# A change to a kernel

A Trainium2 kernel in raw Bass. Each change is traced through the code before it is run; then its result is given, and at the end why.

## The inputs

From the reference program:

~~~python
kernel_name = 'mk_perceiver_d2_seqx_r8_4eccc6'
~~~

The reference program's inputs, by name, type and shape:

~~~text
x: float32 [8, 32, 256]
ctx_2048: float32 [8, 512, 256]
mask_BxS2_bk0: bool [8, 512]
L0_attn_norm_w: float32 [256]
L0_attn_norm_b: float32 [256]
L0_attn_x_proj_w: float32 [256, 256]
L0_attn_dt_proj_w: float32 [256, 128]
L0_attn_dt_proj_b: float32 [256]
L0_attn_A_log: float32 [256, 64]
L0_attn_D_param: float32 [256]
L0_attn_out_proj_w: float32 [256, 256]
L0_ffn_gate_w: float32 [256, 64]
L0_ffn_bias: float32 [64]
L0_ffn_w_gate: float32 [64, 256, 96]
L0_ffn_w_up: float32 [64, 256, 96]
L0_ffn_w_down: float32 [64, 96, 256]
L0_ffn_ws_gate: float32 [256, 96]
L0_ffn_ws_up: float32 [256, 96]
L0_ffn_ws_down: float32 [96, 256]
L1_xattn_Wq: float32 [256, 256]
L1_xattn_bq: float32 [256]
L1_xattn_Wkv: float32 [256, 512]
L1_xattn_bkv: float32 [512]
L1_xattn_Wp: float32 [256, 256]
L1_xattn_bp: float32 [256]
L1_attn_W_in: float32 [1024, 256]
L1_attn_conv_w: float32 [512, 1, 4]
L1_attn_conv_b: float32 [512]
L1_attn_W_out: float32 [256, 512]
L1_attn_W_mlp1: float32 [1024, 256]
L1_attn_W_mlp2: float32 [256, 1024]
L1_ffn_gate_weight: float32 [16, 256]
L1_ffn_w_gate: float32 [16, 256, 176]
L1_ffn_w_up: float32 [16, 256, 176]
L1_ffn_w_down: float32 [16, 176, 256]
L1_ffn_ws_gate: float32 [256, 352]
L1_ffn_ws_up: float32 [256, 352]
L1_ffn_ws_down: float32 [352, 256]
~~~

## The kernel

This version passes the check below. Parts that the changes do not touch are left out, as marked.

~~~python
import concourse.bass as bass
from concourse import mybir
from contextlib import ExitStack
F32 = mybir.dt.float32
BF16 = mybir.dt.bfloat16
F16 = mybir.dt.float16
I32 = mybir.dt.int32
ALU = mybir.AluOpType
ACT = mybir.ActivationFunctionType
AX = mybir.AxisListType
ds = bass.ds
P = 128
B, L, D = 8, 32, 256
T = B * L
TC = T // P
KC = D // P
S = 512
NK = B * S
NKC = NK // P
# ... lines 20 to 40 left out
H, HD = 16, 16
# ... lines 42 to 44 left out
class Steps:
    def __init__(self, eng, sem):
        self.eng, self.sem, self.n = eng, sem, 0
    def __call__(self, ins):
        self.n += 1
        ins.then_inc(self.sem, 1)
        self.eng.wait_ge(self.sem, self.n)
class LayerNorm:
# ... lines 53 to 61 left out
    def vector(self, dve, step, out, in_, done=None, each=None):
# ... lines 63 to 69 left out
        nc.vector.tensor_scalar(self.ve[:, :], self.mv[:, :, 1], LN_EPS, None, ALU.add).then_inc(self.var_ready, 1)
# ... lines 71 to 102 left out
    def sb(name, shape, dt=F32):
        return ctx.enter_context(nc.sbuf_tensor(name, shape, dt))
    def banks(name):
        return ctx.enter_context(nc.psum_tensor(name, [P, 8, 512], F32))
    def sem(name):
        return ctx.enter_context(nc.semaphore(name))
# ... lines 109 to 115 left out
    g["before"] = sb("before_bf16", [P, P], BF16)
# ... lines 117 to 123 left out
def xattn0_stage(nc, d, g):
    ctx, sb, banks, sem = scope(nc)
    x, ident, identb = g["x"], g["ident"], g["identb"]
    with ctx:
# ... lines 128 to 141 left out
        ps = banks("a_psum")
# ... lines 143 to 150 left out
        scores_ready = sem("a_scores_ready")
# ... lines 152 to 159 left out
        with nc.Block() as block:
# ... lines 161 to 187 left out
            def _(dve):
# ... lines 189 to 195 left out
                for t in range(TC):
                    dve.wait_ge(scores_ready, t + 1)
# ... lines 198 to 210 left out
            def _(act):
                ln.scalar(act)
                act.wait_ge(xnT_psum, 1)
                nc.scalar.activation(xnT[:, :, :], ps[:, 7, :].rearrange("p (k t) -> p k t", k=KC),
                                     ACT.Copy).then_inc(xnT_ready, 1)
# ... lines 216 to 219 left out
                for t in range(TC):
                    act.wait_ge(expT_psum, t + 1)
                    nc.scalar.activation(exT[:, t, :, :], ps[:, 2 + t, :].rearrange("p (c q) -> p c q", q=P),
                                         ACT.Copy).then_inc(expT_ready, 1)
            @block.tensor
            def _(pe):
# ... lines 226 to 229 left out
                for t in range(TC):
# ... lines 231 to 236 left out
                    last.then_inc(scores_ready, 1)
# ... lines 238 to 252 left out
def scan_stage(nc, d, g):
    ctx, sb, banks, sem = scope(nc)
# ... lines 255 to 260 left out
    with ctx:
# ... lines 262 to 283 left out
        ps = banks("b_psum")
# ... lines 285 to 334 left out
        def diagonal(eng, done, t, lo, hi):
            axes = [P, hi - lo, P]
            eng.tensor_tensor(bdiag[t][:, lo:hi, :], ident[:, :].unsqueeze(1).to_broadcast(axes),
                              bc[:, t, lo:hi].unsqueeze(2).to_broadcast(axes), ALU.mult).then_inc(done, 1)
        with nc.Block() as block:
# ... lines 340 to 371 left out
            def _(dve):
# ... lines 373 to 393 left out
                nc.vector.tensor_scalar(sp_u[:, :, :], sp_e[:, :, :], 1.0, None, ALU.add).then_inc(spu_ready, 1)
# ... lines 395 to 406 left out
                nc.vector.tensor_tensor(dtT[:, :, :], sp_z[:, :, :], sp_e[:, :, :], ALU.add).then_inc(dt_ready, 1)
# ... lines 408 to 413 left out
                def scan(c, n, m, s, more):
# ... lines 415 to 417 left out
                    nc.vector.tensor_tensor_scan(h[s][:, :], dA[s % 2][:, :], ps[:, 2 * (s % 2):2 * (s % 2) + 2, :]
                                                 .rearrange("p a b -> p (a b)"), 0.0, ALU.mult, ALU.add).then_inc(h_ready, 1)
                def pair(c, n, m, s):
                    dve.wait_ge(hc_ready, m + 1)
                    hv = h[s][:, :].rearrange("p (t n q) -> p t n q", t=TC, n=NT)
                    nc.vector.tensor_tensor(hv[:, :, 0:NT // 2], hv[:, :, 0:NT // 2], hv[:, :, NT // 2:NT],
                                            ALU.add).then_inc(pair_ready, 1)
# ... lines 425 to 444 left out
            def _(act):
# ... lines 446 to 452 left out
                for k in range(DCH):
                    astep(nc.scalar.activation(sp_l[:, k, :], ps[:, 4, k * T:(k + 1) * T], ACT.Abs,
                                               bias=cols[:, 2, k:k + 1]))
                for k in range(DCH):
                    nc.scalar.activation(sp_e[:, k, :], sp_l[:, k, :], ACT.Exp, scale=-1.0).then_inc(spe_ready, 1)
# ... lines 458 to 461 left out
                for t in range(TC):
                    with act.Fori(EDGES[3], EDGES[4]) as n:
                        nc.scalar.activation(bdiag[t][:, ds(n, 1), :], ident[:, :].unsqueeze(1), ACT.Copy,
                                             scale=bc[:, t, ds(n, 1)]).then_inc(act_diag_ready, 1)
                act.wait_ge(dt_ready, 1)
                act.wait_ge(edges_ready, 2)
                def decay(c, n, m, s, more):
# ... lines 469 to 471 left out
                    for j in range(NT):
                        nc.scalar.activation(out[:, :, j, :, 1:L], src, ACT.Exp,
                                             scale=A[:, c, ds(n * NT + j, 1)]).then_inc(dA_ready, 1)
# ... lines 475 to 597 left out
def route1_logits(nc, dve, step, r, sem_max):
    dve.wait_ge(r.logits_ready, 1)
    step(nc.vector.tensor_reduce(r.nmax[:, :], r.logits_psum, AX.X, ALU.max, negate=True))
    step(nc.vector.tensor_tensor(r.scores[:, :, :], r.logits_psum,
                                 r.nmax[:, :].unsqueeze(2).to_broadcast([P, TC, E1]), ALU.add))
    nc.vector.tensor_copy(r.logit[:, :, :], r.scores[:, :, :]).then_inc(sem_max, 1)
def route1(nc, dve, step, r, sem_exp, g):
    dve.wait_ge(sem_exp, 1)
    step(nc.vector.tensor_reduce(r.sum[:, :], r.scores[:, :, :], AX.X, ALU.add))
    step(nc.vector.reciprocal(r.sum[:, :], r.sum[:, :]))
    step(nc.vector.tensor_tensor(r.ext[:, :, 0:E1], r.scores[:, :, :],
                                 r.sum[:, :].unsqueeze(2).to_broadcast([P, TC, E1]), ALU.mult))
# ... lines 610 to 616 left out
def moe_stage(nc, d, g, moe):
    ctx, sb, banks, sem = scope(nc)
    x, ident = g["x"], g["ident"]
    nm = moe.name
# ... lines 621 to 625 left out
    with ctx:
# ... lines 627 to 634 left out
        r.scores = sb(nm + "_scores", [P, TC, experts])
# ... lines 636 to 644 left out
        if first:
            r.bias = sb(nm + "_bias", [P, E0])
# ... lines 647 to 658 left out
        ps = banks(nm + "_psum")
# ... lines 660 to 686 left out
        def half_steps(eng, body):
            rounds = moe.groups // UN
            with eng.Fori(0, rounds - 1) as i:
                for s in range(UN):
                    for t in range(TC):
                        body(i * UN + s, s, t, i * (2 * UN) + (2 + 2 * s + t), i, False)
            for s in range(UN):
                grp = (rounds - 1) * UN + s
                for t in range(TC):
                    body(grp, s, t, 2 + 2 * grp + t, rounds - 1, s == UN - 1)
        with nc.Block() as block:
            @block.sync
            def _(sp):
                sp.dma_start(gate_w[:, :, :], d[f"gate{nm}"]).then_inc(small_in, 16)
                if first:
                    sp.dma_start(r.bias[:, :], d["bias0"]).then_inc(small_in, 16)
                    for s in range(2, UN):
                        sp.dma_start(slots[s], d["w0"][s]).then_inc(g["w0_in"][s], 16)
                    with sp.Fori(0, moe.groups // UN - 1) as i:
                        for s in range(UN):
                            sp.wait_ge(down_done, i * (2 * UN) + (4 + 2 * s))
                            sp.dma_start(slots[s].unsqueeze(1), d["w0"][ds(i * UN + (UN + s), 1), :, :]
# ... lines 709 to 717 left out
            def _(dve):
# ... lines 719 to 733 left out
                def weigh(grp, s, t, q, i, end):
# ... lines 735 to 738 left out
                    wv = r.w[:, t, ds(grp * moe.per, moe.per)].unsqueeze(2).to_broadcast([P, moe.per, W // moe.per])
# ... lines 740 to 744 left out
                for t in range(TC):
                    step(nc.vector.tensor_tensor(x[:, t, :], x[:, t, :], ACC[t], ALU.add))
            @block.scalar
            def _(act):
                ln.scalar(act)
                act.wait_ge(xnT_psum, 1)
                nc.scalar.activation(xnT[:, :, :], ps[:, 6, :].rearrange("p (k t) -> p k t", k=KC),
                                     ACT.Copy).then_inc(xnT_ready, 1)
                if first:
                    act.wait_ge(r.logits_ready, 1)
                    nc.scalar.activation(r.scores[:, :, :], r.logits_psum, ACT.Sigmoid).then_inc(score_ready, 1)
                else:
                    act.preload_act_table(ACT.Exp)
                    act.wait_ge(max_ready, 1)
                    nc.scalar.activation(r.scores[:, :, :], r.logit[:, :, :], ACT.Exp).then_inc(score_ready, 1)
# ... lines 760 to 763 left out
                def copy_aT(t, q, rows):
# ... lines 765 to 767 left out
                    if full:
                        last = nc.scalar.activation(aT[t][:, 0:len(full), :], av[:, 0:len(full), :], ACT.Copy)
                    if len(full) < len(rows):
                        c, k = rows[-1]
                        last = nc.scalar.activation(aT[t][0:k, c, :], av[0:k, c, :], ACT.Copy)
# ... lines 773 to 786 left out
            def _(pe):
# ... lines 788 to 803 left out
                def turn(t, q, rows):
                    pe.wait_ge(a_ready, q + 1)
                    for c, k in rows:
                        last = nc.tensor.transpose(AT[t][0:k, c * P:(c + 1) * P], a[t][:, c * P:c * P + k], ident[:, :])
                    last.then_inc(aT_psum, 1)
# ... lines 809 to 814 left out
                def weights(grp, s):
                    if first:
                        return moe.parts(slots[s], W)
                    return [v.rearrange("p o k f -> p (o k) f") for v in (
                        g["w1"][:, ds(grp, 1), 0:KC * W].rearrange("p o (k f) -> p o k f", k=KC),
                        g["w1"][:, ds(grp, 1), KC * W:2 * KC * W].rearrange("p o (k f) -> p o k f", k=KC),
                        g["w1"][:, ds(grp, 1), 2 * KC * W:].rearrange("p o (k f) -> p o k f", k=DC))]
# ... lines 822 to 831 left out
                for t in range(TC):
                    turn(t, t, rc_shared)
# ... lines 834 to 837 left out
                if first:
                    pe.wait_ge(sel_ready, 1)
                    for t in range(TC):
                        if t:
                            nc.tensor.matmul(r.count_psum[:, t, :], g["onesb"][:, :], r.selb[:, 0, :], start=True, stop=False)
                        last = nc.tensor.matmul(r.count_psum[:, t, :], g["before"][:, :], r.selb[:, t, :],
                                                start=(t == 0), stop=True)
                    last.then_inc(count_ready, 1)
                def half(grp, s, t, q, i, end):
                    turn(t, q, rc)
# ... lines 848 to 855 left out
def layer1_memory(nc, d, g, sb, sem):
    g["v"] = sb("v", [P, NKC, D])
# ... lines 858 to 866 left out
PRODUCTS = ((0, 0), (0, 1), (0, 2), (1, 0), (1, 1), (2, 0))
QROWS = len(PRODUCTS) * HD
def quantize_queries(nc, step, src, scaled, out, rest, s, rs, absmax, qs, done):
    f3, i3, q3, r3 = (a[:, :, :].rearrange("p t (h e) -> p (t h) e", e=HD) for a in (src, scaled, out, rest))
    axes = [P, TC * H, HD]
    step(nc.vector.tensor_reduce(absmax, f3, AX.X, ALU.max, apply_absolute_value=True))
    step(nc.vector.tensor_scalar(s, absmax, 1.0 / 127.0, 1e-8, ALU.mult, ALU.max))
    step(nc.vector.reciprocal(rs, s))
    step(nc.vector.tensor_tensor(i3, f3, rs.unsqueeze(2).to_broadcast(axes), ALU.mult))
    step(nc.vector.tensor_scalar(i3, i3, ROUND, ROUND, ALU.add, ALU.subtract))
    step(nc.vector.tensor_tensor(q3, i3, s.unsqueeze(2).to_broadcast(axes), ALU.mult))
    def columns(part):
        return [qs[:, :, :, j * HD:(j + 1) * HD].rearrange("p t h e -> p (t h) e")
# ... lines 880 to 889 left out
def kv_stage(nc, d, g):
    ctx, sb, banks, sem = scope(nc)
    x, ident, identb = g["x"], g["ident"], g["identb"]
    STEPS = NKC // KPS
    KEYS = KPS * P
    with ctx:
# ... lines 896 to 919 left out
        ps = banks("k_psum")
# ... lines 921 to 944 left out
        def all_steps(eng, body):
            for s in range(2):
                body(s, s, 0, True)
            with eng.Fori(1, STEPS // 2 - 1) as i:
                for s in range(2):
                    body(i * 2 + s, s, i, True)
            for s in range(2):
                body(STEPS - 2 + s, s, STEPS // 2 - 1, False)
# ... lines 953 to 956 left out
        with nc.Block() as block:
            @block.sync
            def _(sp):
# ... lines 960 to 964 left out
                def load(m, s, i, more):
                    if more:
                        ahead = m * KEYS + 2 * KEYS
                        if not isinstance(m, int):
                            ahead = sp.snap(ahead)
                        sp.wait_ge(kv_psum, m + 1)
                        sp.dma_start(cT[s][:, :, :], d["ctxT"][:, :, ds(ahead, KEYS)]).then_inc(cT_in[s], 16)
                all_steps(sp, load)
            @block.vector
            def _(dve):
# ... lines 975 to 979 left out
                step(nc.vector.tensor_scalar(bq[:, :], bq[:, :], HD ** -0.5, None, ALU.mult))
                dve.wait_ge(q_psum, 1)
                step(nc.vector.scalar_tensor_tensor(qf[:, :, :], ps[:, 5, :].rearrange("p (t c) -> p t c", t=TC), HD ** -0.5,
                                                    bq[:, :].unsqueeze(1).to_broadcast([P, TC, D]), ALU.mult, ALU.add))
# ... lines 984 to 990 left out
                def quantize_keys(m, s, i, more):
                    step.n = m * CH + lead
                    k4 = psum_kv(s, 0).rearrange("p c (h e) -> p c h e", e=HD)
                    i3 = ki[:, :, :].rearrange("p c (h e) -> p (c h) e", e=HD)
                    i4 = ki[:, :, :].rearrange("p c (h e) -> p c h e", e=HD)
# ... lines 996 to 998 left out
                    step(nc.vector.tensor_reduce(am4, k4, AX.X, ALU.max, apply_absolute_value=True))
                    step(nc.vector.tensor_scalar(sc[:, :], am[:, :], 1.0 / 127.0, 1e-8, ALU.mult, ALU.max))
                    step(nc.vector.reciprocal(rs[:, :], sc[:, :]))
                    nc.vector.tensor_tensor(i4, k4, rs4.unsqueeze(3).to_broadcast([P, KPS, H, HD]), ALU.mult).then_inc(k_read, 1)
                    dve.wait_ge(k_read, m + 3)
                    step(nc.vector.tensor_scalar(i3, i3, ROUND, ROUND, ALU.add, ALU.subtract))
                    dve.wait_ge(rest_ready, m + 1)
                    nc.vector.tensor_tensor(kq[s][:, :, :].rearrange("p c (h e) -> p (c h) e", e=HD), i3,
                                            sc[:, :].unsqueeze(2).to_broadcast([P, KPS * H, HD]), ALU.mult).then_inc(kq_ready, 1)
                    if isinstance(m, int) and m == STEPS - 1:
# ... lines 1009 to 1020 left out
                    step(nc.vector.tensor_reduce(vstep[:, :], v[:, ds(m * KPS, KPS), :].rearrange("p c n -> p n c"), AX.X,
# ... lines 1022 to 1028 left out
            def _(pool):
# ... lines 1030 to 1036 left out
                def split(m, s, i, more):
                    if isinstance(m, int) and m == STEPS - 1:
# ... lines 1039 to 1045 left out
            def _(act):
# ... lines 1047 to 1049 left out
                nc.scalar.activation(bias_part[0][:, :], bkv[:, :], ACT.Copy).then_inc(bias_ready, 1)
                for q in range(1, K_PARTS):
                    act.wait_ge(bias_ready, 1 + 2 * q)
                    nc.scalar.activation(bias_part[q][:, :], bias_rest[q - 1][:, :], ACT.Copy).then_inc(bias_ready, 1)
                    if q == 1:
                        act.wait_ge(xnT_psum, 1)
                        nc.scalar.activation(xnT[:, :, :], ps[:, 4, :].rearrange("p (k t) -> p k t", k=KC),
                                             ACT.Copy).then_inc(xnT_ready, 1)
                act.wait_ge(bias_ready, 2 * K_PARTS)
                for q in range(K_PARTS):
                    row = slice(32 * q, 32 * q + 1)
                    nc.scalar.activation(bias_rows[row, :], bias_part[q][row, :], ACT.Copy).then_inc(bias_ready, 1)
                act.preload_act_table(ACT.Copy)
                act.sem_inc(kT_ready, 2)
                act.sem_inc(v_read, 2)
                def copy_values(m, s):
                    act.wait_ge(kv_psum, m + 1)
                    nc.scalar.activation(v[:, ds(m * KPS, KPS), :], psum_kv(s, 1), ACT.Copy).then_inc(v_read, 1)
                def copy_turned(m, s, i):
                    act.wait_ge(kT_psum, m + 3)
                    act.wait_ge(kT_stored[s], i * 16 + 16)
                    nc.scalar.activation(kT[s][:, :, :], psT[s], ACT.Copy).then_inc(kT_ready, 1)
                def store(m, s):
                    act.wait_ge(kT_ready, m + 3)
                    act.dma_start(g["kT_store"][:, :, ds(m * KEYS, KEYS)], kT[s][:, :, :]).then_inc(kT_stored[s], 16)
                def split(m, s, i, more):
                    act.wait_ge(kq_ready, m + 1)
                    act.wait_ge(kT_psum, m + 1)
                    nc.scalar.activation(parts[s][:, 0], kq[s][:, :, :], ACT.Copy).then_inc(part0_ready, 1)
                    if more or s == 0:
                        copy_values(m + 1, 1 - s)
                    before = not (isinstance(m, int) and m == 0)
                    final = isinstance(m, int) and m == STEPS - 1
                    if before and not final:
                        copy_turned(m - 1, 1 - s, i - 1 + s)
                    act.wait_ge(rest_ready, m + 3)
                    nc.scalar.activation(parts[s][:, 1], rest[s][:, :, :], ACT.Copy).then_inc(part1_ready, 1)
                    if before:
# ... lines 1088 to 1095 left out
            def _(pe):
# ... lines 1097 to 1120 left out
                def turn(m, s, i, more):
                    if more:
                        project(m + 2, s, i + 1)
                    else:
                        pe.wait_ge(k_read, STEPS + 1)
                        keep_warm(nc, g, ps[:, 0, :], 12 if s == 0 else 6)
                    pe.wait_ge(part2_ready, m + 1)
                    pe.wait_ge(kT_ready, m + 1)
                    for q in range(K_PARTS):
                        for k in range(KC):
                            for j in range(KPS):
                                last = nc.tensor.transpose(psT[s][:, q * KC + k, j * P:(j + 1) * P],
                                                           parts[s][:, q, j, k * P:(k + 1) * P], identb[:, :])
                    last.then_inc(kT_psum, 1)
# ... lines 1135 to 1137 left out
                all_steps(pe, turn)
LOG255 = 5.541263545158426
HALF_ULP_ONE = 1024.0
def xattn1_stage(nc, d, g):
    ctx, sb, banks, sem = scope(nc)
    x, ident, identb = g["x"], g["ident"], g["identb"]
    QT = 4
    QUARTER = NK // QT
    CPQ = QUARTER // P
# ... lines 1147 to 1155 stand in the diff
        spent = g["w0_early"][:, :, :].rearrange("p s f -> p (s f)")
        qs = g["qs"]
        qT = sb("d_qT", [P, H, T], BF16)
        kst = [sb(f"d_kst{s}", [QROWS, NK], BF16) for s in range(2)]
        ident16 = sb("d_ident_f16", [P, P], F16)
        nm = sb("d_nmax", [P, TC, H, QT])
        zp = sb("d_zpart", [P, TC, H, QT])
        mm = sb("d_mm", [P, TC, H])
        mb = sb("d_mm_log255", [P, TC, H])
        rz = sb("d_rz", [P, TC, H])
        dm = sb("d_dm", [P, TC, H, QT])
# ... lines 1167 to 1185 stand in the diff
        ident_ready = sem("d_ident_ready")
        qT_psum = sem("d_qT_psum")
        qTa_ready = sem("d_qTa_ready")
        qTv_ready = sem("d_qTv_ready")
        scores_ready = sem("d_scores_ready")
        nm_ready = sem("d_nm_ready")
        mm_ready = sem("d_mm_ready")
        mb_ready = sem("d_mb_ready")
        e_ready = sem("d_e_ready")
# ... lines 1195 to 1200 stand in the diff
        vall_ready = sem("d_vall_ready")
        rsv_ready = sem("d_rsv_ready")
        vhf_ready = sem("d_vhf_ready")
        vh_ready = sem("d_vh_ready")
        o_ready = sem("d_o_ready")
        dm_ready = sem("d_dm_ready")
        de_ready = sem("d_de_ready")
        o_scaled = sem("d_o_scaled")
        oT_psum = sem("d_oT_psum")
# ... lines 1210 to 1228 stand in the diff
                for s in range(2):
                    sp.wait_ge(g["kT_stored"][s], 16 * (NKC // KPS // 2 + 1))
                parts = d["kT_scratch"].rearrange("(q c) n -> q c n", q=K_PARTS)
                def load_keys(row, s):
                    for j, (_, pk) in enumerate(PRODUCTS):
                        sp.dma_start(kst[s][j * HD:(j + 1) * HD, :], parts[pk, ds(row, HD), :]).then_inc(k_in[s], 16)
                for s in range(2):
                    load_keys(s * HD, s)
# ... lines 1237 to 1252 stand in the diff
                    if m >= 2:
                        pool.wait_ge(vh_ready, m - 1)
                    nc.gpsimd.tensor_tensor(vhf[s][:, :, :], g["v"][:, :, cols],
                                            rsv[:, cols].unsqueeze(1).to_broadcast([P, NKC, HD]), ALU.mult).then_inc(vhf_ready, 1)
                def round_head(m, s):
                    scale_values(m, s)
                    for j in range(APH):
# ... lines 1260 to 1268 stand in the diff
            @block.vector
            def _(dve):
                step = Steps(dve, chain)
                nc.vector.tensor_copy(ident16[:, :], identb[:, :]).then_inc(ident_ready, 1)
                for b in (1, 3):
                    dve.wait_ge(qT_psum, b + 1)
# ... lines 1275 to 1319 stand in the diff
                dve.wait_ge(de_ready, 1)
                dve.wait_ge(e_ready, APH * H)
                step(nc.vector.tensor_tensor(zp[:, :, :, :], zp[:, :, :, :], dm[:, :, :, :], ALU.mult))
                step(nc.vector.tensor_reduce(rz[:, :, :], zp[:, :, :, :], AX.X, ALU.add))
                step(nc.vector.tensor_scalar(rz[:, :, :], rz[:, :, :], 255.0, None, ALU.mult))
                step(nc.vector.reciprocal(rz[:, :, :], rz[:, :, :]))
                dve.wait_ge(o_ready, H)
                o4 = o[:, :, :].rearrange("p t (h e) -> p t h e", e=HD)
                step(nc.vector.tensor_tensor(o4, o4, rz[:, :, :].unsqueeze(3).to_broadcast([P, TC, H, HD]), ALU.mult))
                nc.vector.tensor_tensor(o[:, :, :], o[:, :, :], sv[:, :].unsqueeze(1).to_broadcast([P, TC, D]),
                                        ALU.mult).then_inc(o_scaled, 1)
                dve.wait_ge(w_in, 32)
                step(nc.vector.tensor_tensor(x[:, :, :], x[:, :, :], bp[:, :].unsqueeze(1).to_broadcast([P, TC, D]), ALU.add))
                dve.wait_ge(out_psum, 1)
                step(nc.vector.tensor_tensor(x[:, :, :], x[:, :, :], ps[:, 1, :].rearrange("p (t c) -> p t c", t=TC), ALU.add))
            @block.scalar
            def _(act):
                act.preload_act_table(ACT.Exp)
                for b in (0, 2):
                    act.wait_ge(qT_psum, b + 1)
# ... lines 1340 to 1369 stand in the diff
                act.wait_ge(oT_psum, 1)
                nc.scalar.activation(oT[:, :, :], ps[:, 0, :].rearrange("p (k t) -> p k t", k=KC),
                                     ACT.Copy).then_inc(oT_ready, 1)
            @block.tensor
            def _(pe):
                for hd in range(H):
                    for t in range(TC):
                        q = hd * TC + t
                        last = nc.tensor.transpose(flatb[0:QROWS, q * P:(q + 1) * P], qs[:, t, hd, 0:QROWS], identb[:, :])
                    if hd % HPB == HPB - 1:
                        last.then_inc(qT_psum, 1)
# ... lines 1381 to 1433 stand in the diff
                transpose_tokens(nc, ps[:, 0, :], o, ident).then_inc(oT_psum, 1)
                keep_warm(nc, g, ps[:, 2, :], 2)
                pe.wait_ge(oT_ready, 1)
                for t in range(TC):
                    for k in range(KC):
                        last = nc.tensor.matmul(ps[:, 1, t * D:(t + 1) * D], oT[:, k, t * P:(t + 1) * P], wp[:, k, :],
                                                start=(k == 0), stop=(k == KC - 1))
                last.then_inc(out_psum, 1)
def rms_norm(nc, dve, step, out, in_, ss, root_ready, count, done):
    dve.wait_ge(root_ready, count)
    step(nc.vector.tensor_scalar(ss[:, :, 1], ss[:, :, 1], 1e-12, None, ALU.max))
    step(nc.vector.reciprocal(ss[:, :, 1], ss[:, :, 1]))
    step(nc.vector.tensor_scalar(ss[:, :, 1], ss[:, :, 1], D ** 0.5, None, ALU.mult))
    nc.vector.tensor_tensor(out[:, :, :], in_[:, :, :], ss[:, :, 1:2].to_broadcast([P, TC, D]), ALU.mult).then_inc(done, 1)
def conv_stage(nc, d, g):
    ctx, sb, banks, sem = scope(nc)
# ... lines 1450 to 1452 left out
    with ctx:
# ... lines 1454 to 1470 left out
        ps = banks("e_psum")
# ... lines 1472 to 1491 left out
        with nc.Block() as block:
# ... lines 1493 to 1500 left out
            def _(dve):
# ... lines 1502 to 1509 left out
                for c in range(EC):
                    dve.wait_ge(xz_psum, c // 2 + 1)
                    step(nc.vector.tensor_scalar(xc[:, c, :], xz(c), conv[:, c, CONV - 1:CONV], conv[:, c, CONV:CONV + 1],
                                                 ALU.mult, ALU.add))
                    acc = xc[:, c, :].rearrange("p (b l) -> p b l", l=L)
                    src = xz(c).rearrange("p (b l) -> p b l", l=L)
                    for j in range(1, CONV):
                        ins = nc.vector.scalar_tensor_tensor(acc[:, :, j:L], src[:, :, 0:L - j],
                                                             conv[:, c, CONV - 1 - j:CONV - j], acc[:, :, j:L],
                                                             ALU.mult, ALU.add)
# ... lines 1520 to 1526 left out
                for t in range(TC):
                    nc.vector.tensor_tensor(y1[:, t, :], y[:, t, :], ps[:, 4 + t, 0:D], ALU.add).then_inc(y_ready, 1)
                rms_norm(nc, dve, step, hn, y1, ss, root_ready, 2, hn_ready)
                step(nc.vector.tensor_tensor(x[:, :, :], x[:, :, :], y1[:, :, :], ALU.add))
# ... lines 1531 to 1535 left out
                step(nc.vector.tensor_tensor(x[:, :, :], x[:, :, :], ps[:, 6:8, 0:D], ALU.add))
            @block.scalar
            def _(act):
# ... lines 1539 to 1544 left out
                def copy_hT(dst, count):
                    act.wait_ge(hT_psum, count)
                    nc.scalar.activation(dst[:, :, :], ps[:, 6 + count - 1, :].rearrange("p (k t) -> p k t", k=KC),
                                         ACT.Copy).then_inc(hT_ready, 1)
# ... lines 1549 to 1602 left out
    ctx, sb, banks, sem = scope(nc)
# ... lines 1604 to 1611 left out
    ctx, sb, banks, sem = scope(nc)
# ... lines 1613 to 1625 left out
def kernel(**inputs):
# ... lines 1627 to 1634 left out
    ctxt = i["ctx_2048"].reshape(NK, D)
# ... lines 1636 to 1692 left out
    d["kT_scratch"] = nc.dram_tensor("kT_scratch", (3, D, NK), BF16).ap()
# ... lines 1694 to 1696 left out
~~~

## The check

Each version is built for the chip and then run in the instruction-level simulator with its race detector on. The run must end, and the outputs must be finite and agree with the reference within bounds. A version can fail by a data race, a semaphore race, a deadlock, NaN or inf, wrong values, a read of memory that it has not written, or a refusal by the build. The simulator fills memory that was never written with NaN and refuses most reads of bytes that still belong to an earlier tile.

## Change 1, to the kernel above

~~~diff
--- before.py
+++ after.py
@@ -1147,9 +1147,13 @@
     APH = TC * QT
     HPB = 4
     LOADED = 16 * len(PRODUCTS)
-    SLOT = (0, 1, 0, 1, 2, 0, 1, 2)
-    AV_BANK = 4
+    BY_DMA = (0,)
+    BY_PE = tuple(j for j in range(APH) if j // QT not in BY_DMA)
+    EVEN = tuple(j for j in BY_PE if j % 2 == 0)
+    ODD = tuple(j for j in BY_PE if j % 2 == 1)
+    RING = tuple(j for j in BY_PE if j < 2) + ("values",) + tuple(j for j in BY_PE if j >= 2)
     TURN_BANK = 6
+    UNROLL, LEAD = 6, 4
     with ctx:
         wp = sb("d_wp", [P, KC, D])
         bp = sb("d_bp", [P, D])
@@ -1167,19 +1171,19 @@
         lift = [sb(f"d_lift{t}", [P, QT]) for t in range(TC)]
         e = [sb(f"d_e{j}", [P, QUARTER])[:, :] for j in range(4)] \
             + [spent[:, j * QUARTER:(j + 1) * QUARTER] for j in range(4)]
-        r = [sb(f"d_rounded{j}", [P, QUARTER], F16) for j in range(APH)]
-        pT = [sb(f"d_probsT{s}", [P, TC, NKC, P], BF16) for s in range(2)]
+        r = [sb(f"d_rounded{t}", [P, NK], F16) for t in range(TC)]
+        pT = [sb(f"d_probsT{s}", [P, TC, NKC, P], F16) for s in range(2)]
+        unlift = sb("d_minus_1024", [P, P], F16)
         vall = sb("d_v_absmax", [P, D])
         sv = sb("d_v_scale", [P, D])
         rsv = sb("d_v_rscale", [P, D])
         vhf = [sb(f"d_vh_scaled{s}", [P, NKC, HD]) for s in range(2)]
-        vh = [sb(f"d_vh{s}", [P, NKC, HD], BF16) for s in range(2)]
+        vh = [sb(f"d_vh{s}", [P, NKC, HD], F16) for s in range(2)]
         o = sb("d_o", [P, TC, D])
         oT = sb("d_oT", [P, KC, T])
         ps = banks("d_psum")
         flat = ps[:, :, :].rearrange("p a b -> p (a b)")
         flatb = flat.bitcast(BF16)
-        turned = [ps[:, TURN_BANK + b, :].bitcast(F16) for b in range(2)]
         chain = sem("d_dve_chain")
         w_in = sem("d_w_in")
         k_in = [sem(f"d_k_in{s}") for s in range(2)]
@@ -1195,6 +1199,7 @@
         lift_ready = sem("d_lift_ready")
         r_ready = sem("d_r_ready")
         turn_psum = sem("d_turn_psum")
+        turned_in = [sem(f"d_turned_in{t}") for t in range(TC)]
         even_copied = sem("d_even_copied")
         odd_copied = sem("d_odd_copied")
         av_done = sem("d_av_done")
@@ -1210,19 +1215,27 @@
         oT_ready = sem("d_oT_ready")
         out_psum = sem("d_out_psum")
         def rounds(eng, body):
-            for m in range(2):
-                body(m, m, 0)
-            with eng.Fori(1, H // 2) as i:
-                for s in range(2):
-                    body(i * 2 + s, s, i)
+            for m in range(LEAD):
+                body(m, m, m // 2)
+            with eng.Fori(0, (H - LEAD) // UNROLL) as i:
+                for c in range(LEAD, LEAD + UNROLL):
+                    body(i * UNROLL + c, c, i * (UNROLL // 2) + c // 2)
             for m in range(H, H + 2):
-                body(m, m % 2, H // 2)
+                body(m, m, m // 2)
         def live(m, lo, hi):
             return not isinstance(m, int) or lo <= m < hi
-        def quarter(j):
-            return flat[:, SLOT[j] * QUARTER:(SLOT[j] + 1) * QUARTER]
+        def quarter(c, j):
+            slot = (c * APH + j) % 3
+            return flat[:, slot * QUARTER:(slot + 1) * QUARTER]
+        def turn_bank(c, use):
+            return TURN_BANK + (c * len(RING) + RING.index(use)) % 2
+        def turn_tile(c, j):
+            return ps[:, turn_bank(c, j), :].bitcast(F16)
         def head_cols(m, back):
             return slice((m - back) * HD, (m - back + 1) * HD) if isinstance(m, int) else ds(m * HD - back * HD, HD)
+        def tile_of(a, j):
+            t, f = j // QT, j % QT
+            return a[t][:, f * QUARTER:(f + 1) * QUARTER]
         with nc.Block() as block:
             @block.sync
             def _(sp):
@@ -1237,16 +1250,23 @@
                 for dst, name in ((wp, "wp"), (bp, "bp")):
                     sp.dma_start(dst[:], d[name]).then_inc(w_in, 16)
                 sp.dma_start(g["w_inT"][:, :, :], d["w_inT"]).then_inc(g["w_inT_in"], 16)
-                def refill(m, s):
-                    row = sp.snap(m * HD + 2 * HD)
-                    sp.wait_ge(scores_ready, m * APH + APH)
-                    load_keys(row, s)
-                with sp.Fori(0, H // 2 - 1) as i:
-                    for s in range(2):
-                        refill(i * 2 + s, s)
+                def turn_unit(m, t):
+                    sp.wait_ge(r_ready, m * APH + (t + 1) * QT)
+                    if m >= 2:
+                        sp.wait_ge(av_done, m + 1)
+                    sp.dma_start_transpose(pT[m % 2][:, t, :, :], r[t][:, :]).then_inc(turned_in[t], 16)
+                for m in range(H):
+                    if 0 in BY_DMA:
+                        turn_unit(m, 0)
+                    if m + 2 < H:
+                        sp.wait_ge(scores_ready, m * APH + APH)
+                        load_keys((m + 2) * HD, m % 2)
+                    if 1 in BY_DMA:
+                        turn_unit(m, 1)
             @block.gpsimd
             def _(pool):
                 nc.gpsimd.partition_all_reduce(vall[:, :], g["vam"][:, :], P, RMAX).then_inc(vall_ready, 1)
+                nc.gpsimd.memset(unlift[:, :], -HALF_ULP_ONE).then_inc(ident_ready, 1)
                 pool.wait_ge(rsv_ready, 1)
                 def scale_values(m, s):
                     cols = slice(m * HD, (m + 1) * HD)
@@ -1260,9 +1280,11 @@
                         t, f = j // QT, j % QT
                         pool.wait_ge(lift_ready, m * TC + (t + 1))
                         pool.wait_ge(e_ready, m * APH + (j + 1))
-                        if m >= 1:
-                            pool.wait_ge(turn_psum, m * APH + (j + 1 - APH))
-                        nc.gpsimd.tensor_scalar(r[j][:, :], e[j], lift[t][:, f:f + 1], HALF_ULP_ONE, ALU.mult,
+                        if m >= 1 and j in BY_PE:
+                            pool.wait_ge(turn_psum, (m - 1) * len(BY_PE) + BY_PE.index(j) + 1)
+                        elif m >= 1 and f == 0:
+                            pool.wait_ge(turned_in[t], m * 16)
+                        nc.gpsimd.tensor_scalar(tile_of(r, j), e[j], lift[t][:, f:f + 1], HALF_ULP_ONE, ALU.mult,
                                                 ALU.add).then_inc(r_ready, 1)
                 for m in range(H):
                     round_head(m, m % 2)
@@ -1275,45 +1297,50 @@
                     nc.vector.tensor_copy(qT[0:QROWS, b * HPB:(b + 1) * HPB, :],
                                           flatb[0:QROWS, b * HPB * T:(b + 1) * HPB * T]
                                           .rearrange("p (h t) -> p h t", h=HPB)).then_inc(qTv_ready, 1)
-                dve.wait_ge(vall_ready, 1)
-                step(nc.vector.tensor_scalar(sv[:, :], vall[:, :], 1.0 / 127.0, 1e-8, ALU.mult, ALU.max))
-                nc.vector.reciprocal(rsv[:, :], sv[:, :]).then_inc(rsv_ready, 1)
-                def search(m, j):
+                def value_scale():
+                    dve.wait_ge(vall_ready, 1)
+                    step(nc.vector.tensor_scalar(sv[:, :], vall[:, :], 1.0 / 127.0, 1e-8, ALU.mult, ALU.max))
+                    nc.vector.reciprocal(rsv[:, :], sv[:, :]).then_inc(rsv_ready, 1)
+                def search(m, c, j):
                     t, f = j // QT, j % QT
                     dve.wait_ge(scores_ready, m * APH + (j + 1))
-                    nc.vector.tensor_reduce(nm[:, t, ds(m, 1), f:f + 1], quarter(j).unsqueeze(1), AX.X, ALU.max,
+                    nc.vector.tensor_reduce(nm[:, t, ds(m, 1), f:f + 1], quarter(c, j).unsqueeze(1), AX.X, ALU.max,
                                             negate=True).then_inc(nm_ready, 1)
                     if f == QT - 1:
                         dve.wait_ge(nm_ready, m * APH + (j + 1))
                         nc.vector.tensor_reduce(mm[:, t, ds(m, 1)], nm[:, t, ds(m, 1), :], AX.X, ALU.min).then_inc(mm_ready, 1)
                         dve.wait_ge(mm_ready, m * TC + (t + 1))
                         nc.vector.tensor_scalar(mb[:, t, ds(m, 1)], mm[:, t, ds(m, 1)], LOG255, None, ALU.add).then_inc(mb_ready, 1)
-                def copy_even(m, s, j):
+                def copy_even(m, c, j):
                     t, f = j // QT, j % QT
-                    dve.wait_ge(turn_psum, m * APH + (j + 1 - APH))
+                    dve.wait_ge(turn_psum, m * len(BY_PE) + (BY_PE.index(j) + 1 - len(BY_PE)))
                     if live(m, 3, H + 2):
                         dve.wait_ge(av_done, m)
-                    nc.vector.tensor_scalar(pT[1 - s][:, t, f * CPQ:(f + 1) * CPQ, :].rearrange("p c q -> p (c q)"),
-                                            turned[j % 2], -HALF_ULP_ONE, None, ALU.add).then_inc(even_copied, 1)
-                def finish(m):
+                    nc.vector.tensor_scalar(pT[1 - c % 2][:, t, f * CPQ:(f + 1) * CPQ, :].rearrange("p c q -> p (c q)"),
+                                            turn_tile(c, j), -HALF_ULP_ONE, None, ALU.add).then_inc(even_copied, 1)
+                def finish(m, c):
                     dve.wait_ge(av_done, m + 1)
-                    nc.vector.tensor_copy(o[:, :, head_cols(m, 2)], ps[:, AV_BANK:AV_BANK + TC, 0:HD]).then_inc(o_ready, 1)
-                def round_values(m, s):
+                    nc.vector.tensor_copy(o[:, :, head_cols(m, 2)], ps[:, turn_bank(c, "values"), 0:TC * HD]
+                                          .rearrange("p (t e) -> p t e", t=TC)).then_inc(o_ready, 1)
+                def round_values(m, c):
+                    s = c % 2
                     dve.wait_ge(vhf_ready, m + 1)
                     if live(m, 2, H):
                         dve.wait_ge(av_done, m + 1)
                     nc.vector.tensor_scalar(vh[s][:, :, :], vhf[s][:, :, :], ROUND, ROUND, ALU.add, ALU.subtract)\
                       .then_inc(vh_ready, 1)
-                def vector_head(m, s, i):
+                def vector_head(m, c, i):
                     for j in range(APH):
                         if live(m, 0, H):
-                            search(m, j)
-                        if j % 2 == 0 and live(m, 1, H + 1):
-                            copy_even(m, s, j)
-                        if j == 1 and live(m, 2, H + 2):
-                            finish(m)
+                            search(m, c, j)
+                        if isinstance(m, int) and m == 0 and j == 2:
+                            value_scale()
+                        if j in EVEN and live(m, 1, H + 1):
+                            copy_even(m, c, j)
+                        if j == 2 and live(m, 2, H + 2):
+                            finish(m, c)
                         if j == 5 and live(m, 0, H):
-                            round_values(m, s)
+                            round_values(m, c)
                 rounds(dve, vector_head)
                 nc.vector.tensor_tensor(dm[:, :, :, :], mm[:, :, :].unsqueeze(3).to_broadcast([P, TC, H, QT]), nm[:, :, :, :],
                                         ALU.subtract).then_inc(dm_ready, 1)
@@ -1340,30 +1367,30 @@
                     nc.scalar.activation(qT[0:QROWS, b * HPB:(b + 1) * HPB, :],
                                          flatb[0:QROWS, b * HPB * T:(b + 1) * HPB * T]
                                          .rearrange("p (h t) -> p h t", h=HPB), ACT.Copy).then_inc(qTa_ready, 1)
-                def exps(m, j):
+                def exps(m, c, j):
                     t, f = j // QT, j % QT
                     act.wait_ge(nm_ready, m * APH + (j + 1))
                     if live(m, 1, H):
                         act.wait_ge(r_ready, m * APH + (j + 1 - APH))
-                    nc.scalar.activation(e[j].unsqueeze(1), quarter(j).unsqueeze(1), ACT.Exp, bias=nm[:, t, ds(m, 1), f],
+                    nc.scalar.activation(e[j].unsqueeze(1), quarter(c, j).unsqueeze(1), ACT.Exp, bias=nm[:, t, ds(m, 1), f],
                                          accum_out=zp[:, t, ds(m, 1), f]).then_inc(e_ready, 1)
                     if f == QT - 1:
                         act.wait_ge(mb_ready, m * TC + (t + 1))
                         nc.scalar.activation(lift[t][:, :].unsqueeze(1), nm[:, t, ds(m, 1), :], ACT.Exp, scale=-1.0,
                                              bias=mb[:, t, ds(m, 1)]).then_inc(lift_ready, 1)
-                def copy_odd(m, s, j):
+                def copy_odd(m, c, j):
                     t, f = j // QT, j % QT
-                    act.wait_ge(turn_psum, m * APH + (j + 1 - APH))
+                    act.wait_ge(turn_psum, m * len(BY_PE) + (BY_PE.index(j) + 1 - len(BY_PE)))
                     if live(m, 3, H + 2):
                         act.wait_ge(av_done, m)
-                    nc.scalar.activation(pT[1 - s][:, t, f * CPQ:(f + 1) * CPQ, :].rearrange("p c q -> p (c q)"),
-                                         turned[j % 2], ACT.Copy, bias=-HALF_ULP_ONE).then_inc(odd_copied, 1)
-                def scalar_head(m, s, i):
+                    nc.scalar.activation(pT[1 - c % 2][:, t, f * CPQ:(f + 1) * CPQ, :].rearrange("p c q -> p (c q)"),
+                                         turn_tile(c, j), ACT.Copy, bias=-HALF_ULP_ONE).then_inc(odd_copied, 1)
+                def scalar_head(m, c, i):
                     for j in range(APH):
                         if live(m, 0, H):
-                            exps(m, j)
-                        if j % 2 == 1 and live(m, 1, H + 1):
-                            copy_odd(m, s, j)
+                            exps(m, c, j)
+                        if j in ODD and live(m, 1, H + 1):
+                            copy_odd(m, c, j)
                 rounds(act, scalar_head)
                 act.wait_ge(dm_ready, 1)
                 nc.scalar.activation(dm[:, :, :, :], dm[:, :, :, :], ACT.Exp).then_inc(de_ready, 1)
@@ -1381,53 +1408,63 @@
                 pe.sem_inc(av_done, 2)
                 pe.wait_ge(qTa_ready, 2)
                 pe.wait_ge(qTv_ready, 2)
-                pe.wait_ge(ident_ready, 1)
-                def scores(m, s, i, j):
+                pe.wait_ge(ident_ready, 2)
+                def scores(m, c, i, j):
                     t, f = j // QT, j % QT
                     if j == 0:
-                        pe.wait_ge(k_in[s], i * LOADED + LOADED)
-                    if j == 4 and live(m, 2, H):
-                        pe.wait_ge(o_ready, m - 1)
-                    elif j == 4:
-                        if live(m, 1, H):
-                            pe.wait_ge(e_ready, m * APH)
+                        pe.wait_ge(k_in[c % 2], i * LOADED + LOADED)
+                    if live(m, 1, H) or j >= 3:
+                        pe.wait_ge(e_ready, m * APH + (j - 2))
+                    for b in range(QUARTER // 512):
+                        at = f * QUARTER + b * 512
+                        last = nc.tensor.matmul(quarter(c, j)[:, b * 512:(b + 1) * 512], qT[0:QROWS, ds(m, 1), t * P:(t + 1) * P],
+                                                kst[c % 2][0:QROWS, at:at + 512], start=True, stop=True)
+                    last.then_inc(scores_ready, 1)
+                def bank_free(m, use):
+                    at, back = RING.index(use) - 2, 0
+                    while at < 0:
+                        at, back = at + len(RING), back + 1
+                    before = RING[at]
+                    if before == "values":
+                        if live(m, 2 + back, H + 2):
+                            pe.wait_ge(o_ready, m - (1 + back))
+                    elif live(m, 1 + back, H + 2):
+                        copied, some = ((even_copied, EVEN), (odd_copied, ODD))[before % 2]
+                        pe.wait_ge(copied, m * len(some) + (some.index(before) + 1 - (1 + back) * len(some)))
+                def turn(m, c, j):
+                    pe.wait_ge(r_ready, m * APH + (j + 1 - APH))
+                    bank_free(m, j)
+                    for b in range(CPQ):
+                        last = nc.tensor.transpose(turn_tile(c, j)[:, b * P:(b + 1) * P], tile_of(r, j)[:, b * P:(b + 1) * P],
+                                                   ident16[:, :])
+                    last.then_inc(turn_psum, 1)
+                def values(m, c, t):
+                    out = ps[:, turn_bank(c, "values"), t * HD:(t + 1) * HD]
+                    if t == 0:
+                        bank_free(m, "values")
+                        pe.wait_ge(vh_ready, m - 1)
+                    if t in BY_DMA:
+                        pe.wait_ge(turned_in[t], m * 16 - 16)
                     else:
-                        before = {0: -2, 1: -1, 2: 1, 3: 2, 5: 3, 6: 4, 7: 5}[j]
-                        if live(m, 1, H) or before > 0:
-                            pe.wait_ge(e_ready, m * APH + before)
-                    for c in range(QUARTER // 512):
-                        at = f * QUARTER + c * 512
-                        last = nc.tensor.matmul(quarter(j)[:, c * 512:(c + 1) * 512], qT[0:QROWS, ds(m, 1), t * P:(t + 1) * P],
-                                                kst[s][0:QROWS, at:at + 512], start=True, stop=True)
-                    last.then_inc(scores_ready, 1)
-                def turn(m, j):
-                    pe.wait_ge(r_ready, m * APH + (j + 1 - APH))
-                    copied = (even_copied, odd_copied)[j % 2]
-                    if live(m, 2, H + 1) or j >= 2:
-                        pe.wait_ge(copied, m * (APH // 2) + (j // 2 - APH // 2))
-                    for c in range(CPQ):
-                        last = nc.tensor.transpose(turned[j % 2][:, c * P:(c + 1) * P], r[j][:, c * P:(c + 1) * P], ident16[:, :])
-                    last.then_inc(turn_psum, 1)
-                def values(m, s):
-                    pe.wait_ge(even_copied, m * (APH // 2) - APH // 2)
-                    pe.wait_ge(odd_copied, m * (APH // 2) - APH // 2)
-                    pe.wait_ge(vh_ready, m - 1)
-                    pe.wait_ge(e_ready, (m * APH) if live(m, 0, H) else H * APH)
-                    if not live(m, 0, H + 1):
-                        pe.wait_ge(o_ready, H - 1)
-                    for t in range(TC):
-                        for c in range(NKC):
-                            last = nc.tensor.matmul(ps[:, AV_BANK + t, 0:HD], pT[s][:, t, c, :], vh[s][:, c, :],
-                                                    start=(c == 0), stop=(c == NKC - 1))
-                    last.then_inc(av_done, 1)
-                def tensor_head(m, s, i):
+                        pe.wait_ge(even_copied, m * len(EVEN) - len(EVEN))
+                        pe.wait_ge(odd_copied, m * len(ODD) - len(ODD))
+                    for b in range(NKC):
+                        last = nc.tensor.matmul(out, pT[c % 2][:, t, b, :], vh[c % 2][:, b, :], start=(b == 0),
+                                                stop=(b == NKC - 1 and t not in BY_DMA))
+                        if t in BY_DMA:
+                            last = nc.tensor.matmul(out, unlift[:, :], vh[c % 2][:, b, :], start=False, stop=(b == NKC - 1))
+                    if t == TC - 1:
+                        last.then_inc(av_done, 1)
+                def tensor_head(m, c, i):
                     for j in range(APH):
                         if live(m, 0, H):
-                            scores(m, s, i, j)
-                        if live(m, 1, H + 1):
-                            turn(m, j)
+                            scores(m, c, i, j)
+                        if j == 2 and live(m, 2, H + 2):
+                            values(m, c, 1)
+                        if j in BY_PE and live(m, 1, H + 1):
+                            turn(m, c, j)
                         if j == 1 and live(m, 2, H + 2):
-                            values(m, s)
+                            values(m, c, 0)
                 rounds(pe, tensor_head)
                 keep_warm(nc, g, ps[:, 2, :], 3)
                 pe.wait_ge(o_scaled, 1)
~~~

### Trace

1. The hunks in order.
 - Constants: `SLOT`, `AV_BANK` go; `BY_DMA=(0,)`, `BY_PE`, `EVEN`, `ODD`, `RING`, `UNROLL, LEAD = 6, 4` come.
 - Buffers: `r` becomes two [P, NK] F16 tiles, `pT` and `vh` become F16, `unlift` [P,P] F16 is new, `turned` goes.
 - Semaphore `turned_in[t]` is new.
 - `rounds`, `quarter`, `turn_bank`, `turn_tile`, `tile_of` are rewritten or new.
 - Sync: an unrolled loop with `dma_start_transpose` r[0] to pT, and the key refills.
 - Pool: memset of `unlift` and new waits before writing `r`.
 - Vector: `value_scale` moves to m=0, j=2; `copy_even`, `finish` and `round_values` are reindexed.
 - Scalar: `exps`, `copy_odd`.
 - Tensor: `scores`, `bank_free`, `turn`, `values` split per t.

2. Numbers. TC=2, QT=4, APH=8, NK=4096, QUARTER=1024, CPQ=8, NKC=32. BY_PE=(4,5,6,7), EVEN=(4,6), ODD=(5,7), RING=("values",4,5,6,7), length 5. Three score slots of 1024 fp32 use banks 0-5; banks 6 and 7 serve the ring.

3. Does the loop body cover every head with consistent residues? LEAD=4 gives m=0..3; (16-4)/6=2 trips with c=4..9, so m=4..15; then 16, 17 with c=m. In a trip m=6i+c: the slot (8c+j)%3 shifts by 48i, divisible by 3; the ring index 5c shifts by 30i, even; c%2 equals m%2. The key count i*3+c//2 equals m//2. Tail c=16,17 equals m. For the dynamic body `live` is always true; m runs 4..15, inside every `live` range used. The indices agree.

4. Score slots: use n=8m+j reuses the slot of n-3, so exps of n-3 must be done, e_ready>=8m+j-2. Code: `e_ready, m*APH+(j-2)`; m=0, j<3 skips it. At m=0 those first writes hit banks 0-5, which held `flatb` q transposes; `qTa_ready, 2` and `qTv_ready, 2` are waited on. The search read of n-3 precedes its exp through nm_ready. This closes.

5. Does the ring order match the PE issue order? In `tensor_head`: j=1 gives values(0), j=2 gives values(1), j=4..7 the turns. `bank_free` looks two back. For "values" (index 0): at=-2+5=3, back=1, before=RING[3]=6; waits even_copied >= 2m+(1+1-4)=2m-2, the copy of j=6 in round m-1, where cumulative copies through round m-1 equal 2(m-1). It matches. For 4: at=-1, so 4, back 1, before 7: odd_copied>=2m-2, matches. For 5: at 0, "values": o_ready>=m-1, `live(m,2)`; finish in round m gives count m-1, matches. For 6: before 4: even>=2m+1-2=2m-1, matches. For 7: before 5, odd>=2m-1, matches.

6. Could the m=16,17 tail read a missing count? Round 17: turns are off (`live(m,1,H+1)`), values on, even_copied>=32; copies total 2*16=32. Round 17 values bank (85%2=1, bank 7); its predecessor two back is j=6 of round 16: (80+3)%2=1, bank 7. Good. Round 1, j=5: predecessor "values" skipped, never run. First ring use is turns at m=1, banks 6/7, earlier flatb use covers H*TC*P bf16=4096*2 bytes, 4 banks only.

7. Bank conflicts: while turn j=4 (bank (5m+1)%2) is written, the other bank holds values read by `finish`. values(0) and values(1) share a bank, both on PE. `start=(b==0)` for t=1 clears has_written of the whole bank; t=0's group finished by then, and its data stays, as the Trainium skill's PSUM page states that only the bits are cleared. In order on the PE queue: scores(j=2) lies between, in another bank. Fine.

8. Does `unlift` fix the offset? r = p*lift + 1024 in F16, so integers 1024..1279 exact (scaled max 255). DMA moves r unlifted; the extra matmul adds sum over k of -1024*vh[k] per block: r^T vh - 1024*sum vh, which is the wanted value. Magnitudes: products to 1279*127, sum over 4096 keys. Interleaved per block, a partial is at most |255*127*4096|=1.3e8 plus 1279*127*128=2.1e7 inside one block; fp32 exact only under 1.7e7, but typical v sums are far smaller and any rounding is relative 1e-7. This is no wrong value.

9. DMA transpose layout. `pT[m % 2][:, t, :, :]` is [P, NKC, P], source r[t] is [P, 4096]; wanted out[p, c, q]=r[q, c*128+p]. A transpose of [128,4096] into 32 blocks of [128,128] is a plausible 3-D form. The Trainium skill's DMA page allows SBUF destination, 2-byte dtype, HWDGE, partitions a multiple of 16; F16 satisfies it and SP issues it. The method's semantics with a 3-D output are not printed; the reader pT[..., b, :] agrees with the block form.

10. Transpose ordering. r[0] writes: the DMA waits r_ready>=8m+4, cumulative over heads, so quarters 0-3 of head m are done. Pool of head m waits `turned_in[t], m*16` at f==0 for j=0; head m-1's DMA gives 16m. Good. For j=4..7: turn_psum>=(m-1)*4+k+1, where the turn of head m-1 runs in round m. Good.

11. pT writers. Transpose of head m writes pT[m%2] for t=0; readers were values of head m-2, in round m; av_done starts at 2 and becomes 2+(m-1)=m+1 after it. `av_done, m+1` with m>=2: matches. copy_even in round m writes pT[1-m%2], head m-1, after values of head m-3, in round m-1: av_done=2+(m-2)=m. Good. values(0) in round m waits turned_in>=16(m-1), head m-2, matches; the race of two DMAs on one semaphore is excluded, as head m+1's transpose needs r, which needs the previous one landed.

12. Semaphore check on SP: key refill waits scores_ready >= 8m+8, then loads into k_in[m%2]; k_in waits 96*(m//2+1). Six DMAs on one semaphore, full count awaited; next six issue only after use. Sync for m=0: transpose waits r_ready 4, then keys for head 2. Does head 2's scoring stall? It is only delay. Could a cycle form? Transpose m waits av_done m+1 from round m's values on PE at j=2; refill m+2 follows. PE round m values(0) at j=1 needs turned_in for head m-2 and vh. PE reaches round m needing keys m, refilled after transpose m-2. Transpose m-2 waits av_done m-1, from round m-2. No cycle.

13. Pool and vector: pool waits rsv_ready first; `value_scale` now runs at m=0, j=2 after search(0..2). Search(2) needs scores 0..2, which need only the initial slots; PE `ident_ready, 2` needs the pool memset, placed before `rsv_ready`. vall needs only vam. PE scores j=3 needs e_ready 1, act only. No cycle. Two increments of ident_ready from vector and pool with a wait for the total 2 leave no ambiguity.

14. Round m vector: search j=0..2, finish at j=2 waits av_done m+1. PE at j=2 runs scores(2) then values(1). PE values(0) at j=1 waits bank copies of round m-1, already issued earlier in vector order. values wants vh_ready>=m-1, head m-2, done. PE turn j=5 needs o_ready m-1, finish at j=2. copy_even(4) follows search(4); scores(4) precedes turn(4) on PE. Pool e_ready/lift: exps of j in head m wait r_ready of head m-1, whose pool waits, for j=4..7, turn_psum of head m-2 in round m-1 and, for j=0..3, `turned_in` of head m-2. No cycle.

15. vh reuse: round_values m at j=5 writes vh[m%2] after av_done m+1. vhf: pool waits vh_ready m-1. The old read of `even_copied` counts for t=1 at round 2: 2 copies, done in round 1. In round 2, is `vh_ready` asked at t=0 only? t=1 follows on the same queue.

16. F16 ranges: vh holds integers up to 127, pT up to 255 for t=1, 1279 for t=0; all exact. pT copies on the scalar side with bias -1024 as before. Space: `r` keeps 16 KiB, `unlift` adds 256 bytes; pT and vh keep their size. `finish` reads 32 columns of one bank and writes o[:, t, e] with matching [P,2,16].

17. End: `keep_warm` writes bank 2, whose last exp use of head 15 was slot reading; the pass had the same bank. PE's last e_ready wait is for n-3 of 127, i.e. 125; uses 125..127 sit in slots 2,0,1; bank 2 is slot 1 (banks 2-3), use 127, j=7 of head 15. Is its exp ordered before? Round 16's turn(7) waits r_ready>=128, which follows e_ready 128. `transpose_tokens` into bank 0 follows o_scaled. Closed.

18. Weighing: no wait was found off by one. The riskiest new access is the DMA transpose from r[0] into pT, held by `r_ready`, `av_done, m + 1` and `turned_in`. The unprinted point is the transpose's 3-D form and the `sem` count of 16 it raises. The forecast is a pass.

Verdict before the run: it passes the check (chance of passing: 77 in 100).

### Result

The version passed the check.

## Why change 1 passed

A near version deadlocked:

~~~text
DeadlockException: Deadlock detected!
simulate(): machine quiescent with 9 timeline(s) still parked — deadlock:
  The program has branches, so an instruction said to be still to come may never run.
  Core 0: PE is stuck at I-7756 (EventSemaphore, just before kernel.py:1452): d_even_copied (Sem230) is 64 and must be >= 65. Everything found on this core that adds to it has run; DVE I-4611 (TensorScalarPtr, kernel.py:1319) is the last in program order.
  Core 0: DVE is stuck at I-4613 (TensorCopy, kernel.py:1323): d_av_done (Sem232) is 17 and must be >= 18. PE I-7823 (Matmult, kernel.py:1452) would add 1, but comes 66 instructions after I-7756, where PE is stuck.
[cut]
~~~

From that version to this one:

~~~diff
--- before.py
+++ after.py
@@ -1148,5 +1148,5 @@
     HPB = 4
     LOADED = 16 * len(PRODUCTS)
-    BY_DMA = ()
+    BY_DMA = (0,)
     BY_PE = tuple(j for j in range(APH) if j // QT not in BY_DMA)
     EVEN = tuple(j for j in BY_PE if j % 2 == 0)
~~~

The likeliest break was the tail. `rounds` runs on to m=17, where `values` still runs, but turns and copies stop after m=16 by `live(m, 1, H + 1)`. A wait there on a copy made in round 17 can never be met.

`BY_DMA = (0,)` keeps this right. `BY_PE` is (4,5,6,7) and `RING` is ("values",4,5,6,7). Two places before "values" wraps round to 6, with `back` 1, so `bank_free` waits for the previous round's copy: 2·17+(1+1−4)=32. `EVEN` is (4,6), and rounds 1 to 16 make 2·16=32 copies, so the wait is met exactly.

With `BY_DMA = ()`, `RING` is (0,1,"values",2,…,7) and two back is 0, in the same round. `live(17, 1, H + 2)` lets the wait through: 4·17+(0+1−4)=65, while 16·4=64 copies exist. The message says this: `d_even_copied (Sem230) is 64 and must be >= 65`. `finish` then stays parked at `d_av_done` 17 of 18, because the values of round 17 never complete (2 initial plus rounds 2 to 16).

The deciding rule, that a wait must not exceed the increments ever made, is read from the code and confirmed by the message. The simulator's pass does not settle the chip's behaviour.

The trace in hindsight. Step 6 decided it. It asked "Could the m=16,17 tail read a missing count?" and found 32 needed against 2·16=32 made; step 5 derived the predecessor of "values" as j=6 of the previous round. That is the very place where the near version hangs.

Step 4 is false in one detail: it says that banks 0-5 held the `flatb` transposes, while 4096 bf16 columns fill only banks 0 to 3, as step 6 counts. The waits it names cover those banks all the same. 

Step 9 rested on a guess: it called the 3-D form of `sp.dma_start_transpose` "a plausible 3-D form". The pass settles in the simulator that the build accepts it and the values agree with the reference within the check's bounds. It also settles the deadlock doubts of steps 12 to 14 there. Nothing was run on a chip.

To carry over. Where a ring's predecessor is computed from a configurable tuple, evaluate the wait in the last drain round for the chosen setting, and check whether the predecessor falls in a round that still produces it.
